# A change to a kernel

A Trainium2 kernel in raw Bass. Each change is traced through the code before it is run; then its result is given, and at the end why.

## The inputs

From the reference program:

~~~python
kernel_name = 'mk_xattn_ffn_d2_seqx_r4_b0ce83'
~~~

The reference program's inputs, by name, type and shape:

~~~text
x: float32 [16, 128, 256]
ctx_768: float32 [16, 128, 192]
L0_xattn_ln1_g: float32 [256]
L0_xattn_ln1_b: float32 [256]
L0_xattn_ln2_g: float32 [192]
L0_xattn_ln2_b: float32 [192]
L0_xattn_Wq: float32 [256, 256]
L0_xattn_bq: float32 [256]
L0_xattn_Wk: float32 [192, 256]
L0_xattn_bk: float32 [256]
L0_xattn_Wv: float32 [192, 256]
L0_xattn_bv: float32 [256]
L0_xattn_Wo: float32 [256, 256]
L0_xattn_bo: float32 [256]
L0_ffn_slot_init: float32 [64, 256]
L0_ffn_slot_scale: float32 [64, 1]
L0_ffn_w1: float32 [128, 512]
L0_ffn_b1: float32 [128]
L0_ffn_w2: float32 [64, 128]
L0_ffn_b2: float32 [64]
L0_ffn_gru_wih: float32 [768, 256]
L0_ffn_gru_whh: float32 [768, 256]
L0_ffn_gru_bih: float32 [768]
L0_ffn_gru_bhh: float32 [768]
L0_ffn_wv: float32 [256, 256]
L0_ffn_bv: float32 [256]
L0_ffn_wo: float32 [256, 256]
L0_ffn_bo: float32 [256]
L0_ffn_tau: float32 [1]
L1_xattn_Wq: float32 [256, 256]
L1_xattn_bq: float32 [256]
L1_xattn_Wk: float32 [192, 256]
L1_xattn_bk: float32 [256]
L1_xattn_Wv: float32 [192, 256]
L1_xattn_bv: float32 [256]
L1_xattn_W1: float32 [256, 512]
L1_xattn_b1: float32 [512]
L1_xattn_W2: float32 [512, 256]
L1_xattn_b2: float32 [256]
L1_ffn_gate_w: float32 [8, 256]
L1_ffn_w13_weight: float32 [8, 1024, 256]
L1_ffn_w2_weight: float32 [8, 256, 512]
~~~

## The kernel

This version passes the check below. Parts that the changes do not touch are left out, as marked.

~~~python
from contextlib import ExitStack
import numpy as np
import concourse.bass as bass
from concourse import mybir
F32 = mybir.dt.float32
ALU = mybir.AluOpType
ACT = mybir.ActivationFunctionType
AXX = mybir.AxisListType.X
P = 128
B, S, D = 16, 128, 256
DC = 192
KD = D // P
GB = 4
GT = GB * S
NG = B // GB
NSLOT, TOPK = 64, 8
NH, HD = 16, 16
HT8 = P // HD
H1 = 2 * D
NE, INTER = 8, 512
NGRP, NPICK = 4, 2
ROW = D + NE
NT = B * S * NPICK // P + NE - 1
EPS = 1e-5
NEG = -3.0e38
def columns(parts):
    at, out = 0, {}
    for name, n in parts:
        out[name] = (at, n)
        at += n
    return out, at
KEEP, KEEP_N = columns([
# ... lines 33 to 36 left out
    ("aW1", KD * H1), ("aW2", H1 // P * D), ("gate", KD * NE),
    ("upper", P), ("col_no", P), ("before_group", NGRP * NGRP), ("before_expert", NE * NE), ("tile_start", B), ("tile_no", NT), ("tile_first", NT), ("expert_no", NE),
])
KEEP_A = KEEP["w1"][0]
FOLD, FOLD_N = columns([
    ("WqT", KD * D), ("WkT", KD * D), ("Wq", KD * D), ("Wo", KD * D), ("WvT", KD * D), ("Wv", KD * D),
    ("whh", KD * 3 * D), ("fwv", KD * D), ("fwoT", KD * D), ("slots", KD * NSLOT),
])
ROWS, ROWS_N = columns([
    ("bo", D), ("slot_scale", NSLOT), ("b2", NSLOT), ("tau", 1), ("fbo", D), ("abv", D), ("ab2", D),
])
def build(nc, x_d, ctx_d, ctxT_d, keep_d, fold_d, rows_d, experts_d, xh_d, out_d):
    with ExitStack() as stack:
        def sb(name, shape, dt=F32):
            return stack.enter_context(nc.sbuf_tensor(name, shape, dt))
        def sem(name):
            return stack.enter_context(nc.semaphore(name))
        ps = stack.enter_context(nc.psum_tensor("ps", [P, 8, 512], F32))
        EXP_N = KD * 2 * INTER + INTER // P * D
        experts = sb("experts", [P, NE * EXP_N])
        carve_at = [NE // 2 * EXP_N]
        def carve(n):
            at = carve_at[0]
            carve_at[0] += n
            assert carve_at[0] <= NE * EXP_N
            return experts[:, at:at + n]
        keep = sb("keep", [P, KEEP_N])
        rows = sb("rows", [P, ROWS_N])
        ring = sb("ring", [P, 6 * 1024])
        def kept(name, t=1):
            at, n = KEEP[name]
            v = keep[:, at:at + n]
            return v.rearrange("p (t n) -> p t n", t=t) if t > 1 else v
        def fold(name, t=KD):
            at, n = FOLD[name]
            return ring[:, at:at + n].rearrange("p (t n) -> p t n", t=t)
        def row(name):
            at, n = ROWS[name]
            return rows[:, at:at + n]
        assert FOLD_N <= 6 * 1024
        ident, ones = kept("ident"), kept("ones")
        qk = sb("qk", [P, KD, D])
        vo = sb("vo", [P, KD, D])
        vo_row = sb("vo_row", [P, D])
        q_col = sb("q_col", [P, KD])
        u_col = sb("u_col", [P, KD])
        w_col = sb("w_col", [P, KD])
        spread = sb("spread", [P, 2 * KD, P])
        slots = sb("slots", [P, KD, NSLOT])
        slot_mean = sb("slot_mean", [P, KD])
        b1_col = sb("b1_col", [P, 1])
        inv_tau = sb("inv_tau", [P, 1])
        b_rz = sb("b_rz", [P, 6])
        gh = sb("gh", [P, 6, NSLOT])
        fvo = sb("fvo", [P, KD, D])
        fvo_row = sb("fvo_row", [P, D])
        a, b, c, d, e, f, XT0, X0, XH0 = (carve(1024) for _ in range(9))
        KT, Q1, YT = (carve(1024).rearrange("p (t n) -> p t n", t=KD) for _ in range(3))
        X0, XH0 = (v.rearrange("p (t n) -> p t n", t=GB) for v in (X0, XH0))
        X1, XH3, X4, XH4 = (sb(t, [P, GB, D]) for t in ("X1", "XH3", "X4", "XH4"))
        V1 = sb("V1", [P, GB, 2, D])
        spare_hf = sb("HF", [P, H1 // P * GT])
        spare_ot = sb("OT", [P, KD * GT])
        def split(v, t):
            return v.rearrange("p (t n) -> p t n", t=t)
        HF, OT, xT0 = split(spare_hf[:, :], H1 // P), split(spare_ot[:, :], KD), split(XT0, KD)
        xT1 = sb("xT1", [P, KD, GT])
        C = split(a[:, 0:GB * DC], GB)
        CH, CT, Q, V = split(b, GB), split(c, KD), split(d, KD), split(e, GB)
        PR, PT = split(f[:, 0:512], GB), split(f[:, 512:1024], GB)
        HT = f[:, 0:512]
        LG, LK, EX, MK = (split(a[:, 256 * n:256 * n + 256], GB) for n in range(4))
        AL, RW = split(b[:, 0:256], GB), b[:, 256:512]
        AT = b[:, 512:1024].rearrange("p (h o n) -> p h o n", h=2, o=2)
        GI, NN = split(c[:, 0:512], KD), split(c[:, 512:1024], KD)
        RZ = split(d, 2)
        DF, SN = split(e[:, 0:512], KD), split(e[:, 512:1024], KD)
        SV = split(f[:, 512:1024], 2)
        KB = [split(ring[:, 1024 * n:1024 * n + 1024], HT8) for n in range(2)]
        PP = [split(ring[:, 1024 * n:1024 * n + 1024], HT8) for n in range(2, 4)]
        PQ = [split(ring[:, 1024 * n:1024 * n + 1024], HT8) for n in range(4, 6)]
        norms = ("xh", "ch", "xh2", "xh3", "xh4")
        stat = {m: sb(f"stat_{m}", [P, GB, 6]) for m in norms}
        mv = {m: sb(f"mv_{m}", [P, GB, 2]) for m in norms}
        var = {m: sb(f"var_{m}", [P, GB]) for m in norms}
        minus_half = sb("minus_half", [P, GB])
        mark = sb("mark", [P, 1])
        nm = sb("nm", [P, GB])
        sm = sb("sm", [P, GB])
        m8 = sb("m8", [P, GB, 8])
        mx = [sb(f"mx{n}", [P, HT8]) for n in range(2)]
        rc = [sb(f"rc{n}", [P, P]) for n in range(2)]
        gl = sb("gl", [P, B, NE])
        PICKS = NPICK * B
        BF16 = mybir.dt.bfloat16
        hot = ring[:, 0:PICKS * P // 2].bitcast(BF16).rearrange("p (k n) -> p k n", k=PICKS)
        hot_tile = ring[:, PICKS * P // 2:PICKS * P // 2 + PICKS * NT].bitcast(BF16).rearrange("p (k v t) -> p k v t", k=PICKS, v=2)
        cmp1, cmp2 = (V1[:, 2 * h:2 * h + 2, :, :].rearrange("p t o n -> p (t o n)") for h in range(2))
        spare = ([XH3[:, n // 2, n % 2 * P:(n % 2 + 1) * P] for n in range(2 * GB)]
                 + [ring[:, 4864 + P * n:4864 + P * (n + 1)] for n in range(2 * GB)])
        prob, masked, first, second, picked, sums, sums2, total, place, work = (v.rearrange("p (b e) -> p b e", b=B) for v in spare[:10])
        one_hot = ring[:, 4096:4096 + PICKS * NT // 2].bitcast(BF16).rearrange("p (k t) -> p k t", k=PICKS)
        g_top, r4, g_ok = (v[:, 0:B * NGRP].rearrange("p (b g) -> p b g", b=B) for v in spare[10:13])
        cols = spare[13]
        g_max, n_tiles, t_off, t_end, e_flt = cols[:, 0:B], cols[:, B:B + NE], cols[:, 24:32], cols[:, 32:40], cols[:, 40:40 + NT]
        pos = spare[14][:, 0:2 * B].rearrange("p (k b) -> p k b", k=2)
        w_sum = spare[14][:, 2 * B:3 * B]
        col_at, tile_at = (spare[14][:, n * B:(n + 2) * B] for n in (3, 5))
        hole = spare[15][:, NT:2 * NT]
        e_min = spare[15][:, 0:NT]
        at_i = sb("at_i", [P, PICKS], mybir.dt.int32)
        e_id = sb("e_id", [P, NT], mybir.dt.int32)
        blank = sb("blank", [P, ROW])
        tile_hot = sb("tile_hot", [P, NT, NE])
        row_no = sb("row_no", [P, NT + 2], mybir.dt.int32)
        row_w = [sb(f"row_w{u}", [P, 1]) for u in range(2)]
        row_w8 = [sb(f"row_w8{u}", [P, NE]) for u in range(2)]
        row_in, row_out = ([sb(f"{t}{u}", [P, 1], mybir.dt.int32) for u in range(2)] for t in ("row_in", "row_out"))
        at = KEEP["wih"][0]
        assert KEEP["aW2"][0] + KEEP["aW2"][1] - at >= 2 * (ROW + D + 2 * INTER)
        XI = [keep[:, at + ROW * n:at + ROW * (n + 1)] for n in range(2)]
        at += 2 * ROW
        XIT = [keep[:, at + D * n:at + D * n + D].rearrange("p (k n) -> p k n", k=KD) for n in range(2)]
        at += 2 * D
        HA = [keep[:, at + INTER * n:at + INTER * n + INTER] for n in range(2)]
        HAT = [keep[:, at + INTER * n:at + INTER * n + INTER].rearrange("p (k n) -> p k n", k=INTER // P) for n in range(2, 4)]
        YO = [spare_ot[:, D * n:D * n + D] for n in range(2)]
        keep_in, fold_in, rows_in = sem("keep_in"), sem("fold_in"), sem("rows_in")
        keep_in2 = sem("keep_in2")
        x_in, c_in, y_in, stored = (sem(t) for t in ("x_in", "c_in", "y_in", "stored"))
        names = ("xh ch ch_pad xT_ps xT cT_ps cT q_ps q v_ps v s_ps nm p pT_ps pT o_ps "
                 "xh2 xT2_ps xT2 h_ps h lg_ps top ex al aT_ps aT si_ps gi gx_ps rz rz_act n_pre n_act sn sv_ps sv fo_ps x2 "
                 "xh3 xb xT3_ps xT3 k_ps k v1_ps v1 q1_ps q1 f_ps f y_ps xh4 xT4_ps xT4 gl_ps gl "
                 "kb sc_ps sub exp pt_ps pt ot_ps ot")
        names += "".join(f" var_{m} rs_{m}" for m in norms)
        s = {n: sem("s_" + n) for n in names.split()}
        fold_ps, fold_ok = sem("fold_ps"), sem("fold_ok")
        v1_zero, half_set = sem("v1_zero"), sem("half_set")
        blank_set, hot_ok, placed = sem("blank_set"), sem("hot_ok"), sem("placed")
        early_in, late_in = ([sem(f"expert_in{n}") for n in range(h * NE // 2, (h + 1) * NE // 2)] for h in range(2))
        weights_ok, weights_in, asked = sem("weights_ok"), sem("weights_in"), sem("asked")
        g_diff, g_exp, picks, counted, routed = (sem(t) for t in ("g_diff", "g_exp", "picks", "counted", "routed"))
        xi_in = [sem(f"xi_in{u}") for u in range(2)]
        xt_ps, xt, gu_ps, silu, act_ok, ha_ps, ha, y_ps, y_ok, picked_ok, no_ok, turns, added = (
            sem("e_" + t) for t in ("xt_ps", "xt", "gu_ps", "silu", "act_ok", "ha_ps", "ha", "y_ps", "y_ok", "picked_ok", "no_ok", "turns", "added"))
        x_g = x_d.rearrange("(g b) p d -> g p b d", b=GB)
        c_g = ctx_d.rearrange("(g b) p d -> g p b d", b=GB)
        out_g, xh_g = (t.rearrange("(g b) p d -> g p b d", b=GB)
                       for t in (v[0:B * S, 0:D].rearrange("(b p) d -> b p d", b=B) for v in (out_d, xh_d)))
        LAST, UNITS = NG - 1, 2 * GB
        AHEAD = 4
        XT_PS, Y_PS = ps[:, 4, 0:D], [ps[:, 5 + u, 0:D] for u in range(2)]
        def tiles_of(eng, step):
            with eng.Fori(0, (NT - 3) // 2) as m:
                step(2 * m + 1, 1, m)
                step(2 * m + 2, 0, m + 1)
        def bank(k):
            return ps[:, k, :]
        def attend_bank(u):
            return 7 if u < UNITS - 1 else 0
        def halves(k):
            return ps[:, k:k + 2, :].rearrange("p t (h n) -> p (t h) n", h=2)
        block = stack.enter_context(nc.Block())
        @block.sync
        def _(sp):
            def rows_of(m):
                sp.wait_ge(s["al"], m)
                sp.dma_start(C, c_g[m]).then_inc(c_in, 16)
                sp.wait_ge(s["x2"], m)
                sp.dma_start(X0, x_g[m]).then_inc(x_in, 16)
            def context_of(m, first=False):
                if not first:
                    sp.wait_ge(s["v1_ps"], m)
                sp.dma_start(YT, ctxT_d[m]).then_inc(y_in, 16)
            sp.dma_start(X0, x_g[0]).then_inc(x_in, 16)
            sp.dma_start(C, c_g[0]).then_inc(c_in, 16)
            sp.dma_start(keep[:, 0:KEEP_A], keep_d[:, 0:KEEP_A]).then_inc(keep_in, 16)
            sp.dma_start(ring[:, 0:FOLD_N], fold_d).then_inc(fold_in, 16)
            sp.dma_start(rows[:, :], rows_d.partition_broadcast(P)).then_inc(rows_in, 16)
            sp.dma_start(keep[:, KEEP_A:KEEP_N], keep_d[:, KEEP_A:KEEP_N]).then_inc(keep_in2, 16)
            context_of(0, first=True)
            for n in range(NE // 2):
                sp.dma_start(experts[:, n * EXP_N:(n + 1) * EXP_N], experts_d[n]).then_inc(early_in[n], 16)
            with sp.Fori(0, LAST) as n:
                rows_of(n + 1)
                context_of(n + 1)
            sp.wait_ge(s["x2"], NG)
            for n in range(NE // 2):
                if n == NE // 2 - 2:
                    sp.wait_ge(s["q1_ps"], NG)
                if n == NE // 2 - 1:
                    sp.wait_ge(s["sc_ps"], UNITS * NG)
                sp.dma_start(experts[:, (NE // 2 + n) * EXP_N:(NE // 2 + n + 1) * EXP_N], experts_d[NE // 2 + n]).then_inc(late_in[n], 16)
            sp.wait_ge(weights_ok, 2)
            sp.dma_start(xh_d[0:B * S, D:ROW].rearrange("(b p) e -> p b e", b=B), prob).then_inc(weights_in, 16)
            sp.wait_ge(added, 16 * NT)
        @block.gpsimd
        def _(pool):
            def root(n, name):
                pool.wait_ge(s["var_" + name], n + 1)
                pool.tensor_tensor(var[name][:, :], var[name][:, :], minus_half[:, :], ALU.pow).then_inc(s["rs_" + name], 1)
            def roots_in(m):
                root(m, "xh")
                pool.memset(CH[:, :, DC:D], 0.0).then_inc(s["ch_pad"], 1)
                root(m, "ch")
            def spread_keys(n, u):
                bb, t = u // 2, u % 2
                if u == 0:
                    pool.wait_ge(s["k"], n + 1)
                if u >= 2:
                    pool.wait_ge(s["sc_ps"], UNITS * n + u - 1)
                pool.tensor_tensor(KB[u % 2], KT[:, t, bb * S:(bb + 1) * S].unsqueeze(1).broadcast_to([P, HT8, S]),
                                   kept("head_mask").unsqueeze(2).broadcast_to([P, HT8, S]), ALU.mult).then_inc(s["kb"], 1)
            def add_bias(n):
                pool.wait_ge(s["xh3"], n + 1)
                pool.tensor_tensor(X1[:, :, :], X1[:, :, :],
                                   row("ab2").unsqueeze(1).broadcast_to([P, GB, D]), ALU.add).then_inc(s["xb"], 1)
            pool.memset(minus_half[:, :], -0.5).then_inc(half_set, 1)
            pool.wait_ge(half_set, 1)
# ... lines 256 to 277 left out
            def fetch(t, u):
                if not isinstance(t, int) or t >= 2:
                    pool.wait_ge(picked_ok, t - 1)
                    pool.wait_ge(xt_ps, t - 1)
                    pool.sem_inc(asked, 1)
                pool.indirect_dma_start(out=XI[u], out_offset=None, in_=xh_d,
                                        in_offset=bass.IndirectOffsetOnAxis(ap=row_in[u][:, 0:1], axis=0)).then_inc(xi_in[u], 16)
# ... lines 285 to 305 left out
        def _(act):
            def rows_turned(m):
                act.wait_ge(s["xT_ps"], m + 1)
                act.copy(xT0, ps[:, 0:2, :]).then_inc(s["xT"], 1)
            def context_turned(m):
                act.wait_ge(s["cT_ps"], m + 1)
                act.copy(CT[:, 0, :], bank(2))
                act.copy(CT[:, 1, :], bank(7)).then_inc(s["cT"], 1)
            def query(m):
                act.wait_ge(s["q_ps"], m + 1)
                for t in range(KD):
                    ins = act.activation(Q[:, t, :], bank(1 + t), ACT.Identity, bias=q_col[:, t:t + 1], scale=kept("ln2_g")[:, t:t + 1])
                ins.then_inc(s["q"], 1)
            def exp_scores(m):
                act.wait_ge(s["nm"], m + 1)
                for t in range(GB):
                    ins = act.activation(PR[:, t, :], bank(2)[:, t * S:(t + 1) * S], ACT.Exp, bias=nm[:, t:t + 1],
                                         scale=float(D) ** -0.5, accum_out=sm[:, t:t + 1])
                ins.then_inc(s["p"], 1)
            def probs_turned(m):
                act.wait_ge(s["pT_ps"], m + 1)
                act.copy(PT, split(bank(2), GB)).then_inc(s["pT"], 1)
            def rows2_turned(m):
                act.wait_ge(s["xT2_ps"], m + 1)
                act.copy(xT0[:, 0, :], bank(2))
                act.copy(xT0[:, 1, :], bank(0)).then_inc(s["xT2"], 1)
            def hidden(m):
                act.wait_ge(s["h_ps"], m + 1)
                act.activation(HT, bank(1), ACT.Gelu, bias=b1_col[:, 0:1], scale=1.0).then_inc(s["h"], 1)
            def exp_logits(m):
                act.wait_ge(s["top"], m + 1)
                for t in range(GB):
                    ins = act.activation(EX[:, t, :], LG[:, t, :], ACT.Exp, bias=nm[:, t:t + 1], scale=inv_tau[:, 0:1])
                ins.then_inc(s["ex"], 1)
            def shares_turned(m):
                act.wait_ge(s["aT_ps"], m + 1)
                for o in range(2):
                    ins = act.activation(AT[:, :, o, :], bank(0)[:, 0:2 * P].rearrange("p (h n) -> p h n", h=2),
                                         ACT.Copy, scale=kept("half_mask")[:, o:o + 1])
                ins.then_inc(s["aT"], 1)
            def gates(m):
                act.wait_ge(s["rz"], m + 1)
                act.activation(RZ, RZ, ACT.Sigmoid).then_inc(s["rz_act"], 1)
            def candidate(m):
                act.wait_ge(s["n_pre"], m + 1)
                for t in range(KD):
                    ins = act.activation(NN[:, t, :], NN[:, t, :], ACT.Tanh, bias=kept("bih")[:, 4 + t:5 + t], scale=1.0)
                ins.then_inc(s["n_act"], 1)
            def key(n):
                act.wait_ge(s["k_ps"], n + 1)
                for k in range(KD):
                    ins = act.activation(KT[:, k, :], bank(5 + k), ACT.Identity, bias=kept("abk")[:, k:k + 1], scale=1.0)
                ins.then_inc(s["k"], 1)
            def rows3_turned(n):
                act.wait_ge(s["xT3_ps"], n + 1)
                act.copy(xT0, ps[:, 1:3, :]).then_inc(s["xT3"], 1)
            def query1(n):
                act.wait_ge(s["q1_ps"], n + 1)
                for t in range(KD):
                    ins = act.activation(Q1[:, t, :], bank(3 + t), ACT.Identity, bias=kept("abq")[:, t:t + 1], scale=1.0)
                ins.then_inc(s["q1"], 1)
            def exp1(n, u):
                act.wait_ge(s["sub"], UNITS * n + u + 1)
                act.activation(PP[u % 2], PP[u % 2], ACT.Exp, scale=float(HD) ** -0.5).then_inc(s["exp"], 1)
            def probs1_turned(n, u):
                act.wait_ge(s["pt_ps"], UNITS * n + u + 1)
                if u >= 2:
                    act.wait_ge(s["ot_ps"], UNITS * n + u - 1)
                act.copy(PQ[u % 2], ps[:, 5:7, :].rearrange("p t (h n) -> p (t h) n", h=4)).then_inc(s["pt"], 1)
            def hidden1(n):
                for m in range(H1 // P):
                    act.wait_ge(s["f_ps"], H1 // P * n + m + 1)
                    ins = act.activation(HF[:, m, :], bank(3 + m), ACT.Relu, bias=kept("ab1")[:, m:m + 1], scale=1.0)
                ins.then_inc(s["f"], 1)
            def rows4_turned(n):
                act.wait_ge(s["xT4_ps"], n + 1)
                act.copy(xT1[:, :, :], ps[:, 3:5, :]).then_inc(s["xT4"], 1)
            def gate_logits(n):
                act.wait_ge(s["gl_ps"], n + 1)
                act.copy(gl[:, bass.ds(n * GB, GB), :], split(bank(7)[:, 0:GB * NE], GB)).then_inc(s["gl"], 1)
            def exp_gate(lo, hi):
                act.wait_ge(g_diff, 1 if hi < B else 2)
                act.activation(prob[:, lo:hi], prob[:, lo:hi], ACT.Exp).then_inc(g_exp, 1)
            def store(n):
                act.wait_ge(s["xh4"], n + 1)
                act.dma_start(out_g[n], X4[:, :, :]).then_inc(stored, 16)
                act.dma_start(xh_g[n], XH4[:, :, :]).then_inc(stored, 16)
# ... lines 393 to 401 left out
            probs_turned(0)
            act.wait_ge(keep_in2, 16)
            key(0)
            rows2_turned(0)
# ... lines 406 to 455 left out
            def turned(t, u):
                act.wait_ge(xt_ps, t + 1)
                act.copy(XIT[u], XT_PS.rearrange("p (k n) -> p k n", k=KD)).then_inc(xt, 1)
            def gate(t, u):
                act.wait_ge(gu_ps, t + 1)
                act.activation(HA[u], ps[:, 2 * u, :], ACT.Silu).then_inc(silu, 1)
            def answer(t, u):
                act.wait_ge(y_ps, t + 1)
                act.wait_ge(turns, t + 1)
                act.copy(YO[u], Y_PS[u]).then_inc(y_ok, 1)
            def step(t, u, half):
                turned(t + 2, u)
                gate(t + 1, 1 - u)
                answer(t - 1, 1 - u)
# ... lines 470 to 479 left out
        def _(pe):
            def mm(out, pairs):
                for k, (w, m) in enumerate(pairs):
                    ins = pe.matmul(out, w, m, start=(k == 0), stop=(k == len(pairs) - 1))
                return ins
            def turn(out, t):
                return pe.transpose(out, t, ident)
            def turn_rows(src, banks):
                for k, o in enumerate(banks):
                    for t in range(GB):
                        ins = turn(bank(o)[:, t * S:(t + 1) * S], src[:, t, k * P:(k + 1) * P])
                return ins
            def turn_x(m):
                pe.wait_ge(s["xh"], m + 1)
                turn_rows(XH0, (0, 1)).then_inc(s["xT_ps"], 1)
            def turn_context(m):
                pe.wait_ge(s["xT"], m + 1)
                pe.wait_ge(s["ch"], m + 1)
                pe.wait_ge(s["ch_pad"], m + 1)
                turn_rows(CH, (2, 7)).then_inc(s["cT_ps"], 1)
            def query(m):
                pe.wait_ge(s["xT"], m + 1)
                pe.wait_ge(s["cT"], m + 1)
                for h in range(KD):
                    ins = mm(bank(1 + h), [(qk[:, k, h * P:(h + 1) * P], xT0[:, k, :]) for k in range(KD)])
                ins.then_inc(s["q_ps"], 1)
            def value(m):
                pe.wait_ge(s["q"], m + 1)
                for t in range(GB):
                    ins = mm(halves(0)[:, t, :], [(CT[:, k, t * S:(t + 1) * S], vo[:, k, :]) for k in range(KD)])
                ins.then_inc(s["v_ps"], 1)
            def score(m):
                pe.wait_ge(s["q"], m + 1)
                for t in range(GB):
                    tok = slice(t * S, (t + 1) * S)
                    ins = mm(bank(2)[:, tok], [(Q[:, k, tok], CT[:, k, tok]) for k in range(KD)])
                ins.then_inc(s["s_ps"], 1)
            def turn_probs(m):
                pe.wait_ge(s["p"], m + 1)
                for t in range(GB):
                    ins = turn(bank(2)[:, t * S:(t + 1) * S], PR[:, t, :])
                ins.then_inc(s["pT_ps"], 1)
            def attend(m):
                pe.wait_ge(s["pT"], m + 1)
                pe.wait_ge(s["v"], m + 1)
                for t in range(GB):
                    ins = mm(halves(0)[:, t, :], [(PT[:, t, :], V[:, t, :])])
                ins.then_inc(s["o_ps"], 1)
            def turn_x2(m):
                pe.wait_ge(s["xh2"], m + 1)
                turn_rows(XH0, (2, 0)).then_inc(s["xT2_ps"], 1)
            def hidden(m):
                pe.wait_ge(s["xT2"], m + 1)
                mm(bank(1), [(w1[:, k, :], xT0[:, k, :]) for k in range(KD)]).then_inc(s["h_ps"], 1)
            def logits(m):
                pe.wait_ge(s["h"], m + 1)
                for t in range(GB):
                    ins = mm(bank(2)[:, t * NSLOT:(t + 1) * NSLOT], [(HT[:, t * S:(t + 1) * S], kept("w2"))])
                ins.then_inc(s["lg_ps"], 1)
# ... lines 539 to 556 left out
            def slot_values(m):
                pe.wait_ge(s["sn"], m + 1)
                for h in range(2):
                    ins = mm(bank(0)[:, h * D:(h + 1) * D], [(SN[:, k, h * P:(h + 1) * P], fvo[:, k, :]) for k in range(KD)])
                ins.then_inc(s["sv_ps"], 1)
            def slot_outputs(m):
                pe.wait_ge(s["sv"], m + 1)
                for t in range(GB):
                    ins = mm(halves(1)[:, t, :], [(AT[:, t // 2, t % 2, :], SV[:, t // 2, :])])
                ins.then_inc(s["fo_ps"], 1)
            def key(n):
                pe.wait_ge(y_in, 16 * (n + 1))
                for h in range(KD):
                    ins = mm(bank(5 + h), [(kept("aWk", KD)[:, k, h * P:(h + 1) * P], YT[:, k, :]) for k in range(KD)])
                ins.then_inc(s["k_ps"], 1)
            def turn_x3(n):
                pe.wait_ge(s["xh3"], n + 1)
                turn_rows(XH3, (1, 2)).then_inc(s["xT3_ps"], 1)
            def value1(n):
                pe.wait_ge(s["k"], n + 1)
                for t in range(GB):
                    ins = mm(halves(5)[:, t, :], [(YT[:, k, t * S:(t + 1) * S], kept("aWv", KD)[:, k, :]) for k in range(KD)])
                ins.then_inc(s["v1_ps"], 1)
            def query1(n):
                pe.wait_ge(s["xT3"], n + 1)
                for h in range(KD):
                    ins = mm(bank(3 + h), [(kept("aWq", KD)[:, k, h * P:(h + 1) * P], xT0[:, k, :]) for k in range(KD)])
                ins.then_inc(s["q1_ps"], 1)
# ... lines 585 to 620 left out
            def outputs1(n, half):
                if not half:
                    pe.wait_ge(s["f"], n + 1)
                for t in (2 * half, 2 * half + 1):
                    ins = mm(halves(3)[:, t, :], [(HF[:, k, t * S:(t + 1) * S], kept("aW2", H1 // P)[:, k, :]) for k in range(H1 // P)])
                if half:
                    ins.then_inc(s["y_ps"], 1)
            def turn_x4(n):
                pe.wait_ge(s["xh4"], n + 1)
                turn_rows(XH4, (3, 4)).then_inc(s["xT4_ps"], 1)
            def gate_logits(n):
                pe.wait_ge(s["xT4"], n + 1)
                for t in range(GB):
                    ins = mm(bank(7)[:, t * NE:(t + 1) * NE], [(xT1[:, k, t * S:(t + 1) * S], kept("gate", KD)[:, k, :]) for k in range(KD)])
                ins.then_inc(s["gl_ps"], 1)
            w1 = kept("w1", 4)
# ... lines 637 to 654 left out
            query(0)
            pe.wait_ge(keep_in2, 16)
            mm(ps[:, 6, 0:1], [(w1[:, 2 + k, :], slot_mean[:, k:k + 1]) for k in range(KD)])
            mm(ps[:, 3, 0:D], [(spread[:, 2 + k, :], fold("fwoT")[:, k, :]) for k in range(KD)]).then_inc(fold_ps, 1)
# ... lines 659 to 741 left out
            mm(ps[:, 1, 0:B * NE], [(ones, flat)]).then_inc(counted, 1)
            for k in range(PICKS):
                if k % B == 0:
                    pe.wait_ge(hot_ok, k // B + 1)
                ins = pe.matmul(ps[:, 2, 0:2 * NT], hot[:, k, :], hot_tile[:, k, :, :].rearrange("p v t -> p (v t)"), start=(k == 0), stop=(k == PICKS - 1))
            ins.then_inc(placed, 1)
            for n in range(NE // 2):
# ... lines 749 to 766 left out
            def turn_act(t, u):
                pe.wait_ge(act_ok, t + 1)
                for k in range(INTER // P):
                    ins = turn(ps[:, 7, k * P:(k + 1) * P], HA[u][:, k * P:(k + 1) * P])
                ins.then_inc(ha_ps, 1)
# ... lines 772 to 779 left out
            def step(t, u, half):
                turn_in(t + 2, u, half + 1)
                gate_up(t + 1, 1 - u)
                down(t - 1, 1 - u)
                turn_act(t, u)
# ... lines 785 to 798 left out
        def _(dve):
# ... lines 800 to 808 left out
            def norm(n, src, out, width, name):
                dve.wait_ge(s["rs_" + name], n + 1)
                for t in range(GB):
                    ins = dve.tensor_scalar(out[:, t, 0:width], src[:, t, 0:width], mv[name][:, t, 0:1], var[name][:, t:t + 1],
                                            ALU.subtract, ALU.mult)
                ins.then_inc(s[name], 1)
# ... lines 815 to 822 left out
            def value(m):
                dve.wait_ge(s["v_ps"], m + 1)
                dve.tensor_tensor(V, halves(0), vo_row[:, :].unsqueeze(1).broadcast_to([P, GB, D]), ALU.add).then_inc(s["v"], 1)
            def most(m):
                dve.wait_ge(s["s_ps"], m + 1)
                dve.tensor_reduce(nm[:, :], split(bank(2), GB), AXX, ALU.max)
                settle()
                dve.tensor_scalar(nm[:, :], nm[:, :], -float(D) ** -0.5, None, ALU.mult).then_inc(s["nm"], 1)
            def over_sum(m):
                dve.wait_ge(s["p"], m + 1)
                dve.reciprocal(sm[:, :], sm[:, :])
                settle()
            def add_attention(m):
                dve.wait_ge(s["o_ps"], m + 1)
                for t in range(GB):
                    dve.scalar_tensor_tensor(X0[:, t, :], halves(0)[:, t, :], sm[:, t:t + 1], X0[:, t, :], ALU.mult, ALU.add)
            def top(m):
                dve.wait_ge(s["lg_ps"], m + 1)
                dve.tensor_tensor(LG, split(bank(2)[:, 0:GB * NSLOT], GB), row("b2").unsqueeze(1).broadcast_to([P, GB, NSLOT]), ALU.add)
                settle()
                for t in range(GB):
# ... lines 844 to 847 left out
                dve.tensor_scalar(nm[:, :], m8[:, :, 0], inv_tau[:, 0:1], -1.0, ALU.mult, ALU.mult).then_inc(s["top"], 1)
                settle()
                dve.tensor_tensor(MK, LK, LG, ALU.is_lt)
            def shares(m):
# ... lines 852 to 858 left out
                settle()
                dve.tensor_tensor(AL, EX, sm[:, :].unsqueeze(2).broadcast_to([P, GB, NSLOT]), ALU.mult).then_inc(s["al"], 1)
            def slot_inputs(m):
                dve.wait_ge(s["si_ps"], m + 1)
# ... lines 863 to 865 left out
                settle()
                dve.tensor_tensor(GI, split(bank(1), KD), RW.unsqueeze(1).broadcast_to([P, KD, 256]), ALU.mult).then_inc(s["gi"], 1)
            def per_batch(v):
                return v.rearrange("p (t n) -> p t n", t=GB)
            def for_batches(v):
                return v.unsqueeze(1).broadcast_to([P, GB, NSLOT])
            def gates(m):
                dve.wait_ge(s["gx_ps"], m + 1)
# ... lines 874 to 878 left out
            def candidate(m):
                dve.wait_ge(s["rz_act"], m + 1)
                for k in range(KD):
                    dve.tensor_tensor(per_batch(NN[:, k, :]), per_batch(RZ[:, 0, k * 256:(k + 1) * 256]), for_batches(gh[:, 4 + k, :]), ALU.mult)
                settle()
                dve.tensor_tensor(NN, NN, split(bank(1), KD), ALU.add).then_inc(s["n_pre"], 1)
            def new_slots(m):
                dve.wait_ge(s["n_act"], m + 1)
                for k in range(KD):
                    dve.tensor_tensor(per_batch(DF[:, k, :]), for_batches(slots[:, k, :]), per_batch(NN[:, k, :]), ALU.subtract)
                settle()
                dve.tensor_tensor(DF, DF, split(RZ[:, 1, :], KD), ALU.mult)
                settle()
                dve.tensor_tensor(SN, DF, NN, ALU.add).then_inc(s["sn"], 1)
            def slot_values(m):
                dve.wait_ge(s["sv_ps"], m + 1)
                dve.tensor_tensor(SV, split(bank(0), 2), fvo_row[:, :].unsqueeze(1).broadcast_to([P, 2, D]), ALU.add).then_inc(s["sv"], 1)
            def add_slots(m):
                dve.wait_ge(s["fo_ps"], m + 1)
                dve.tensor_tensor(X1[:, :, :], X0, halves(1), ALU.add).then_inc(s["x2"], 1)
# ... lines 899 to 906 left out
            def shift(n, u, at=3):
                sc = ps[:, at:at + 2, :].rearrange("p t (h n) -> p (t h) n", h=4)
                dve.wait_ge(s["sc_ps"], UNITS * n + u + 1)
                dve.tensor_reduce(mx[u % 2][:, :], sc, AXX, ALU.max)
                settle()
                if u >= 2:
                    dve.wait_ge(s["pt_ps"], UNITS * n + u - 1)
                dve.tensor_tensor(PP[u % 2], sc, mx[u % 2][:, :].unsqueeze(2).broadcast_to([P, HT8, S]), ALU.subtract).then_inc(s["sub"], 1)
            def divide(n, u):
                bb, t = u // 2, u % 2
                dve.wait_ge(s["ot_ps"], UNITS * n + u + 1)
                o = attend_bank(u)
                dve.reciprocal(rc[u % 2][:, :], bank(o)[:, S:2 * S])
                settle()
                dve.tensor_tensor(OT[:, t, bb * S:(bb + 1) * S], bank(o)[:, 0:S], rc[u % 2][:, :], ALU.mult).then_inc(s["ot"], 1)
            def add_outputs(n):
                dve.wait_ge(s["xb"], n + 1)
                dve.wait_ge(stored, 32 * (n + 1))
                dve.wait_ge(s["y_ps"], n + 1)
                dve.tensor_tensor(X4[:, :, :], X1[:, :, :], halves(3), ALU.add)
            def route(lo, hi):
                n_b, part = hi - lo, lambda v: v[:, lo:hi]
                over = lambda v: part(v).unsqueeze(2).broadcast_to([P, n_b, NE])
                in_groups = lambda v: part(v).rearrange("p b (g e) -> p b g e", g=NGRP)
                def ranks(v, n, before, out):
                    one, two_ = (t[:, 0:n_b * n * n].rearrange("p (b e o) -> p b e o", b=n_b, e=n) for t in (cmp1, cmp2))
                    other, own = part(v).unsqueeze(2).broadcast_to([P, n_b, n, n]), part(v).unsqueeze(3).broadcast_to([P, n_b, n, n])
                    dve.tensor_tensor(one, other, own, ALU.is_gt)
                    dve.tensor_tensor(two_, other, own, ALU.is_equal)
                    settle()
                    dve.tensor_tensor(two_, two_, kept(before, n).unsqueeze(1).broadcast_to([P, n_b, n, n]), ALU.mult)
                    settle()
                    dve.tensor_tensor(one, one, two_, ALU.add)
                    settle()
                    dve.tensor_reduce(part(out), one, AXX, ALU.add)
                    settle()
                dve.wait_ge(s["gl"], hi // GB)
                dve.tensor_reduce(part(g_max), part(gl), AXX, ALU.max)
                settle()
                dve.tensor_tensor(part(prob), part(gl), over(g_max), ALU.subtract).then_inc(g_diff, 1)
                dve.wait_ge(g_exp, 1 if hi < B else 2)
                dve.tensor_reduce(part(g_max), part(prob), AXX, ALU.add)
                settle()
                dve.reciprocal(part(g_max), part(g_max))
                settle()
                dve.tensor_tensor(part(prob), part(prob), over(g_max), ALU.mult)
                settle()
                dve.tensor_reduce(part(g_top), in_groups(prob), AXX, ALU.max)
                settle()
                ranks(g_top, NGRP, "before_group", r4)
                dve.tensor_scalar(part(g_ok), part(r4), float(NPICK), None, ALU.is_lt)
                settle()
                dve.tensor_tensor(in_groups(masked), in_groups(prob), part(g_ok).unsqueeze(3).broadcast_to([P, n_b, NGRP, NE // NGRP]), ALU.mult)
                settle()
                ranks(masked, NE, "before_expert", work)
                dve.tensor_scalar(part(picked), part(work), float(NPICK), None, ALU.is_lt).then_inc(picks, 1)
                dve.tensor_scalar(part(first), part(work), 0.0, None, ALU.is_equal)
                dve.tensor_scalar(part(second), part(work), 1.0, None, ALU.is_equal)
                settle()
                dve.tensor_tensor(part(prob), part(masked), part(picked), ALU.mult)
                settle()
                dve.tensor_reduce(part(w_sum), part(prob), AXX, ALU.add)
                settle()
                dve.reciprocal(part(w_sum), part(w_sum))
                settle()
                dve.tensor_tensor(part(prob), part(prob), over(w_sum), ALU.mult).then_inc(weights_ok, 1)
            norm_in(0)
            dve.wait_ge(rows_in, 16)
            dve.wait_ge(fold_in, 16)
            dve.wait_ge(keep_in, 16)
            dve.tensor_tensor(slots[:, :, :], fold("slots"), row("slot_scale").unsqueeze(1).broadcast_to([P, KD, NSLOT]), ALU.mult)
            dve.tensor_scalar(inv_tau[:, :], row("tau"), -1.0, None, ALU.mult)
            dve.tensor_copy(b_rz[:, :], kept("bhh"))
            settle()
            dve.tensor_tensor(inv_tau[:, :], inv_tau[:, :], row("tau"), ALU.max)
            settle()
            dve.tensor_scalar(inv_tau[:, :], inv_tau[:, :], 0.1, None, ALU.add)
            settle()
            dve.tensor_reduce(slot_mean[:, :], slots[:, :, :], AXX, ALU.add)
            dve.reciprocal(inv_tau[:, :], inv_tau[:, :])
            dve.tensor_tensor(b_rz[:, 0:4], b_rz[:, 0:4], kept("bih")[:, 0:4], ALU.add)
            settle()
            dve.tensor_scalar(slot_mean[:, :], slot_mean[:, :], 1.0 / NSLOT, None, ALU.mult)
            dve.wait_ge(fold_ps, 1)
            dve.tensor_tensor(u_col[:, :], ps[:, 5, 0:KD], kept("bq"), ALU.add)
            dve.tensor_tensor(w_col[:, :], ps[:, 5, 2:2 + KD], kept("bv"), ALU.add)
            settle()
            for k in range(KD):
                dve.tensor_scalar(spread[:, k, :], ones, w_col[:, k:k + 1], None, ALU.mult)
                dve.tensor_scalar(spread[:, 2 + k, :], ones, kept("fbv")[:, k:k + 1], None, ALU.mult)
            settle()
            dve.tensor_copy(mark[:, :], w_col[:, 0:1]).then_inc(fold_ok, 1)
            for m in range(KD):
                dve.tensor_scalar(qk[:, m, :], ps[:, 3, m * D:(m + 1) * D], kept("ln1_g")[:, m:m + 1], None, ALU.mult)
                dve.tensor_scalar(vo[:, m, :], ps[:, 4, m * D:(m + 1) * D], kept("ln2_g")[:, m:m + 1], None, ALU.mult)
            dve.tensor_copy(fvo[:, :, :], split(ps[:, 6, :], KD))
            dve.wait_ge(fold_ps, 2)
            dve.tensor_tensor(q_col[:, :], ps[:, 7, 0:KD], kept("ln2_g"), ALU.mult)
            dve.tensor_tensor(vo_row[:, :], ps[:, 0, 0:D], row("bo"), ALU.add)
            settle()
            dve.tensor_copy(mark[:, :], w_col[:, 0:1]).then_inc(fold_ok, 1)
            value(0)
            most(0)
            dve.wait_ge(fold_ps, 4)
            dve.tensor_tensor(b1_col[:, :], ps[:, 6, 0:1], kept("b1"), ALU.add)
            dve.tensor_tensor(fvo_row[:, :], ps[:, 3, 0:D], row("fbo"), ALU.add)
            dve.tensor_tensor(gh[:, :, :], ps[:, 4, 0:6 * NSLOT].rearrange("p (m n) -> p m n", m=6),
                              b_rz[:, :].unsqueeze(2).broadcast_to([P, 6, NSLOT]), ALU.add)
            settle()
            dve.tensor_copy(mark[:, :], w_col[:, 0:1]).then_inc(fold_ok, 1)
            over_sum(0)
            add_attention(0)
            settle()
            spread_of(X0, D, "xh2")
            norm(0, X0, XH0, D, "xh2")
            top(0)
            shares(0)
            slot_inputs(0)
            gates(0)
            candidate(0)
            new_slots(0)
            slot_values(0)
            add_slots(0)
            settle()
            spread_of(X1, D, "xh3")
            norm(0, X1, XH3, D, "xh3")
            with dve.Fori(0, LAST) as n:
                norm_in(n + 1, lambda: value1(n))
                shift(n, 0)
                shift(n, 1)
                most(n + 1)
                value(n + 1)
                shift(n, 2)
                divide(n, 0)
                over_sum(n + 1)
                shift(n, 3)
                add_attention(n + 1)
                divide(n, 1)
                settle()
                spread_of(X0, D, "xh2")
                shift(n, 4)
                norm(n + 1, X0, XH0, D, "xh2")
                divide(n, 2)
                shift(n, 5)
                divide(n, 3)
                shift(n, 6)
                divide(n, 4)
                shift(n, 7)
                top(n + 1)
                divide(n, 5)
                divide(n, 6)
                divide(n, 7)
                shares(n + 1)
                slot_inputs(n + 1)
                gates(n + 1)
                candidate(n + 1)
                new_slots(n + 1)
                add_outputs(n)
                slot_values(n + 1)
                settle()
                spread_of(X4, D, "xh4")
                add_slots(n + 1)
                settle()
                spread_of(X1, D, "xh3")
                norm(n, X4, XH4, D, "xh4")
                norm(n + 1, X1, XH3, D, "xh3")
            value1(LAST)
            for u in range(UNITS):
                shift(LAST, u, 0 if u % 2 else 3)
                if u >= 2:
                    divide(LAST, u - 2)
            divide(LAST, UNITS - 2)
            divide(LAST, UNITS - 1)
            route(0, B - GB)
            add_outputs(LAST)
            settle()
            spread_of(X4, D, "xh4")
            norm(LAST, X4, XH4, D, "xh4")
            route(B - GB, B)
            dve.wait_ge(counted, 1)
            dve.tensor_copy(total, ps[:, 1, 0:B * NE].rearrange("p (b e) -> p b e", b=B))
            settle()
            here, there, step = total, sums, 1
            while step < B:
                dve.tensor_copy(there[:, 0:step, :], here[:, 0:step, :])
                dve.tensor_tensor(there[:, step:B, :], here[:, step:B, :], here[:, 0:B - step, :], ALU.add)
                settle()
                here, there, step = there, (sums2 if there is sums else sums), 2 * step
            c816 = cmp1[:, 0:NE * B].rearrange("p (e t) -> p e t", e=NE)
            dve.tensor_tensor(c816, here[:, B - 1, :].unsqueeze(2).broadcast_to([P, NE, B]),
                              kept("tile_start").unsqueeze(1).broadcast_to([P, NE, B]), ALU.is_gt)
            settle()
            dve.tensor_reduce(n_tiles, c816, AXX, ALU.add)
            settle()
            c88 = cmp1[:, 0:NE * NE].rearrange("p (e o) -> p e o", e=NE)
            dve.tensor_tensor(c88, kept("before_expert", NE), n_tiles.unsqueeze(1).broadcast_to([P, NE, NE]), ALU.mult)
            settle()
            dve.tensor_reduce(t_off, c88, AXX, ALU.add)
            settle()
            dve.tensor_tensor(t_end, t_off, n_tiles, ALU.add)
            dve.tensor_scalar(t_off, t_off, float(P), None, ALU.mult)
            settle()
            ct8 = cmp1[:, 0:NT * NE].rearrange("p (t e) -> p t e", t=NT)
            dve.tensor_tensor(ct8, t_end.unsqueeze(1).broadcast_to([P, NT, NE]), kept("tile_no").unsqueeze(2).broadcast_to([P, NT, NE]), ALU.is_le)
            dve.tensor_tensor(place, here, total, ALU.subtract)
            settle()
            dve.tensor_reduce(e_flt, ct8, AXX, ALU.add)
            dve.tensor_tensor(place, place, ps[:, 0, 0:B * NE].rearrange("p (b e) -> p b e", b=B), ALU.add)
            settle()
            dve.tensor_scalar(e_id[:, :], e_flt, float(NE - 1), None, ALU.min)
            dve.tensor_scalar(e_min, e_flt, float(NE - 1), None, ALU.min)
            dve.tensor_tensor(place, place, t_off.unsqueeze(1).broadcast_to([P, B, NE]), ALU.add)
            settle()
            for k, which in enumerate((first, second)):
                dve.tensor_tensor(work, place, which, ALU.mult)
                settle()
                dve.tensor_reduce(pos[:, k, :], work, AXX, ALU.add)
                settle()
            at = pos.rearrange("p k b -> p (k b)")
            dve.tensor_copy(at_i[:, :], at)
            settle()
            dve.tensor_scalar(at_i[:, :], at_i[:, :], P - 1, None, ALU.bitwise_and)
            settle()
            dve.tensor_copy(col_at, at_i[:, :])
            settle()
            dve.tensor_tensor(tile_at, at, col_at, ALU.subtract)
            settle()
            dve.tensor_tensor(one_hot, kept("tile_first").unsqueeze(1).broadcast_to([P, PICKS, NT]),
                              tile_at.unsqueeze(2).broadcast_to([P, PICKS, NT]), ALU.is_equal)
            settle()
            dve.tensor_scalar(hot_tile[:, :, 0, :], one_hot, kept("row_next"), None, ALU.mult)
            for k in range(NPICK):
                of_k = slice(k * B, (k + 1) * B)
                dve.tensor_tensor(hot_tile[:, of_k, 1, :], one_hot[:, of_k, :], kept("tile_start").unsqueeze(2).broadcast_to([P, B, NT]), ALU.mult)
            settle()
            for k in range(NPICK):
                dve.tensor_tensor(hot[:, k * B:(k + 1) * B, :], kept("col_no").unsqueeze(1).broadcast_to([P, B, P]),
                                  col_at[:, k * B:(k + 1) * B].unsqueeze(2).broadcast_to([P, B, P]), ALU.is_equal).then_inc(hot_ok, 1)
            dve.tensor_tensor(tile_hot[:, :, :], e_min.unsqueeze(2).broadcast_to([P, NT, NE]),
                              kept("expert_no").unsqueeze(1).broadcast_to([P, NT, NE]), ALU.is_equal)
            dve.memset(row_no[:, NT:NT + 2], 0)
            dve.wait_ge(placed, 1)
            dve.tensor_scalar(hole, ps[:, 2, 0:NT], 0.0, kept("hole_row"), ALU.is_equal, ALU.mult)
            settle()
            dve.scalar_tensor_tensor(hole, ps[:, 2, 0:NT], -1.0, hole, ALU.add, ALU.add)
            settle()
            dve.tensor_tensor(row_no[:, 0:NT], hole, ps[:, 2, NT:2 * NT], ALU.add)
            settle()
            dve.tensor_copy(row_in[0][:, :], row_no[:, 0:1])
            dve.tensor_copy(row_in[1][:, :], row_no[:, 1:2])
            settle()
            dve.tensor_copy(mark[:, :], w_sum[:, 0:1]).then_inc(routed, 1)
            def pick(t, u, half):
                dve.wait_ge(xi_in[u], 16 * (half + 1))
                dve.tensor_tensor(row_w8[u][:, :], tile_hot[:, bass.ds(t, 1), :].rearrange("p t e -> p (t e)"), XI[u][:, D:ROW], ALU.mult)
                dve.tensor_copy(row_in[u][:, :], row_no[:, bass.ds(t + 2, 1)])
                settle()
                dve.tensor_reduce(row_w[u][:, :], row_w8[u][:, :], AXX, ALU.add).then_inc(picked_ok, 1)
            def gated(t, u):
                dve.wait_ge(silu, t + 1)
                dve.wait_ge(picked_ok, t + 1)
                dve.scalar_tensor_tensor(HA[u], HA[u], row_w[u][:, 0:1], ps[:, 2 * u + 1, :], ALU.mult, ALU.mult).then_inc(act_ok, 1)
            def turned(t, u):
                dve.wait_ge(ha_ps, t + 1)
                dve.tensor_copy(HAT[u], ps[:, 7, :].rearrange("p (k n) -> p k n", k=INTER // P)).then_inc(ha, 1)
            def number(t, u):
                dve.wait_ge(turns, t + 1)
                dve.tensor_copy(row_out[u][:, :], row_no[:, bass.ds(t, 1)]).then_inc(no_ok, 1)
            def step(t, u, half):
                pick(t + 2, u, half + 1)
                gated(t + 1, 1 - u)
                turned(t, u)
                number(t - 1, 1 - u)
            pick(0, 0, 0)
            pick(1, 1, 0)
            gated(0, 0)
            pick(2, 0, 1)
            gated(1, 1)
            turned(0, 0)
            tiles_of(dve, step)
            gated(NT - 1, 0)
            for t in range(NT - 3, NT):
                if t > NT - 3:
                    turned(t, t % 2)
                number(t, t % 2)
def packed(parts, width, arrays):
    out = np.zeros((P, width), np.float32)
    for name, (at, n) in parts.items():
        out[:, at:at + n] = np.reshape(arrays[name], (P, n))
    return out
def tiles(w):
    k = -(-w.shape[0] // P)
    full = np.zeros((k * P, w.shape[1]), w.dtype)
    full[:w.shape[0]] = w
    return full.reshape(k, P, w.shape[1]).transpose(1, 0, 2)
def wide(w, n):
    full = np.zeros((w.shape[0], n), w.dtype)
    full[:, :w.shape[1]] = w
    return full
def kernel(**inputs):
    import concourse.bacc as bacc
    from concourse.bass_utils import run_bass_kernel_spmd
    v = {k: np.asarray(a) for k, a in inputs.items()}
    A, Fn, L, M = (lambda n: v["L0_xattn_" + n]), (lambda n: v["L0_ffn_" + n]), (lambda n: v["L1_xattn_" + n]), (lambda n: v["L1_ffn_" + n])
    col = lambda w: tiles(w.reshape(-1, 1))[:, :, 0]
    half = np.zeros((P, 2, 32), np.float32)
    half[:, 0, :HD] = 1
    half[:, 1, HD:] = 1
    keep = packed(KEEP, KEEP_N, {
        "ident": np.eye(P, dtype=np.float32), "ones": np.ones((P, P), np.float32), "ones_half": half,
        "head_mask": np.kron(np.eye(HT8, dtype=np.float32), np.ones((HD, 1), np.float32)),
        "half_mask": np.kron(np.eye(2, dtype=np.float32), np.ones((NSLOT, 1), np.float32)),
        "w1": tiles(Fn("w1").T), "w2": Fn("w2").T, "wih": tiles(Fn("gru_wih").T),
        "aWq": tiles(L("Wq")), "aWk": tiles(L("Wk")), "aWv": tiles(L("Wv")), "aW1": tiles(L("W1")), "aW2": tiles(L("W2")),
        "gate": tiles(M("gate_w").T),
        "upper": np.triu(np.ones((P, P), np.float32), 1),
        "before_group": np.tile(np.tril(np.ones((NGRP, NGRP), np.float32), -1).reshape(1, -1), (P, 1)),
        "before_expert": np.tile(np.tril(np.ones((NE, NE), np.float32), -1).reshape(1, -1), (P, 1)),
        "tile_start": np.tile(P * np.arange(B, dtype=np.float32), (P, 1)), "tile_no": np.tile(np.arange(NT, dtype=np.float32), (P, 1)),
        "expert_no": np.tile(np.arange(NE, dtype=np.float32), (P, 1)),
        "col_no": np.tile(np.arange(P, dtype=np.float32), (P, 1)), "tile_first": np.tile(P * np.arange(NT, dtype=np.float32), (P, 1)),
        "row_next": 1 + np.arange(P, dtype=np.float32), "hole_row": B * S + 1 + np.arange(P, dtype=np.float32),
        "ln1_g": col(A("ln1_g")), "ln1_b": col(A("ln1_b")), "ln2_g": col(A("ln2_g")), "ln2_b": col(A("ln2_b")),
        "bq": col(A("bq")), "bv": col(A("bv")), "b1": col(Fn("b1")), "bih": col(Fn("gru_bih")), "bhh": col(Fn("gru_bhh")),
        "fbv": col(Fn("bv")), "abq": col(L("bq")), "abk": col(L("bk")), "ab1": col(L("b1")),
    })
    fold = packed(FOLD, FOLD_N, {
        "WqT": tiles(A("Wq").T), "WkT": tiles(wide(A("Wk").T, D)), "Wq": tiles(A("Wq")), "Wo": tiles(A("Wo")),
        "WvT": tiles(wide(A("Wv").T, D)), "Wv": tiles(A("Wv")), "whh": tiles(Fn("gru_whh").T),
        "fwv": tiles(Fn("wv")), "fwoT": tiles(Fn("wo").T), "slots": tiles(Fn("slot_init").T),
    })
    rows = np.zeros((ROWS_N,), np.float32)
    for name, a in (("bo", A("bo")), ("slot_scale", Fn("slot_scale")), ("b2", Fn("b2")), ("tau", Fn("tau")),
                    ("fbo", Fn("bo")), ("abv", L("bv")), ("ab2", L("b2"))):
        at, n = ROWS[name]
        rows[at:at + n] = a.reshape(-1)
    ctx = v["ctx_768"]
# ... lines 1244 to 1250 left out
    for name, a in arrays.items():
        a = np.ascontiguousarray(a)
        feed["in_" + name] = a
        args.append(nc.dram_tensor("in_" + name, a.shape, mybir.dt.from_np(a.dtype), kind="ExternalInput").ap())
    out = nc.dram_tensor("out_x", (B * S + P, D), F32, kind="ExternalOutput").ap()
    scratch = [nc.dram_tensor(name, shape, F32, kind="Internal").ap()
# ... lines 1257 to 1261 left out
~~~

## The check

Each version is built for the chip and then run in the instruction-level simulator with its race detector on. The run must end, and the outputs must be finite and agree with the reference within bounds. A version can fail by a data race, a semaphore race, a deadlock, NaN or inf, wrong values, a read of memory that it has not written, or a refusal by the build. The simulator fills memory that was never written with NaN and refuses most reads of bytes that still belong to an earlier tile. The race detector takes semaphore waits and drains, with what follows from them, as order. Queue order serves between TensorE's matmuls and transposes, except in the row-tile case below; on another engine it does not order a compute instruction's write after an earlier compute instruction's read, whatever the distance. It also counts as data races, when nothing orders them, two engines on one PSUM bank and 32-partition quadrant, reads included; two matmuls from different row tiles of one tiling mode into one bank and quadrant; and two Pool instructions in which different Q7 cores both read or both write the same 16 partitions, the cores being counted from each operand's start partition. A wait on an engine's compute instruction covers its earlier compute instructions. Most reads of SBUF or PSUM bytes last written under another tensor's name are refused, padding included.

## Change 1, to the kernel above

~~~diff
--- before.py
+++ after.py
@@ -141,7 +141,10 @@
         g_max, n_tiles, t_off, t_end, e_flt = cols[:, 0:B], cols[:, B:B + NE], cols[:, 24:32], cols[:, 32:40], cols[:, 40:40 + NT]
         pos = spare[14][:, 0:2 * B].rearrange("p (k b) -> p k b", k=2)
         w_sum = spare[14][:, 2 * B:3 * B]
-        col_at, tile_at = (spare[14][:, n * B:(n + 2) * B] for n in (3, 5))
+        col_at, tile_at = (spare[14][:, n * B:(n + 1) * B].bitcast(BF16) for n in (3, 4))
+        tile_first16 = sb("tile_first16", [P, NT], BF16)
+        col_no16 = sb("col_no16", [P, P], BF16)
+        tile_start16 = sb("tile_start16", [P, B], BF16)
         hole = spare[15][:, NT:2 * NT]
         e_min = spare[15][:, 0:NT]
         at_i = sb("at_i", [P, PICKS], mybir.dt.int32)
@@ -1005,6 +1008,9 @@
             dve.tensor_tensor(vo_row[:, :], ps[:, 0, 0:D], row("bo"), ALU.add)
             settle()
             dve.tensor_copy(mark[:, :], w_col[:, 0:1]).then_inc(fold_ok, 1)
+            dve.wait_ge(keep_in2, 16)
+            for to, name in ((tile_first16, "tile_first"), (tile_start16, "tile_start"), (col_no16, "col_no")):
+                dve.tensor_copy(to[:, :], kept(name))
             value(0)
             most(0)
             dve.wait_ge(fold_ps, 4)
@@ -1131,16 +1137,16 @@
             settle()
             dve.tensor_tensor(tile_at, at, col_at, ALU.subtract)
             settle()
-            dve.tensor_tensor(one_hot, kept("tile_first").unsqueeze(1).broadcast_to([P, PICKS, NT]),
+            dve.tensor_tensor(one_hot, tile_first16[:, :].unsqueeze(1).broadcast_to([P, PICKS, NT]),
                               tile_at.unsqueeze(2).broadcast_to([P, PICKS, NT]), ALU.is_equal)
             settle()
             dve.tensor_scalar(hot_tile[:, :, 0, :], one_hot, kept("row_next"), None, ALU.mult)
             for k in range(NPICK):
                 of_k = slice(k * B, (k + 1) * B)
-                dve.tensor_tensor(hot_tile[:, of_k, 1, :], one_hot[:, of_k, :], kept("tile_start").unsqueeze(2).broadcast_to([P, B, NT]), ALU.mult)
+                dve.tensor_tensor(hot_tile[:, of_k, 1, :], one_hot[:, of_k, :], tile_start16[:, :].unsqueeze(2).broadcast_to([P, B, NT]), ALU.mult)
             settle()
             for k in range(NPICK):
-                dve.tensor_tensor(hot[:, k * B:(k + 1) * B, :], kept("col_no").unsqueeze(1).broadcast_to([P, B, P]),
+                dve.tensor_tensor(hot[:, k * B:(k + 1) * B, :], col_no16[:, :].unsqueeze(1).broadcast_to([P, B, P]),
                                   col_at[:, k * B:(k + 1) * B].unsqueeze(2).broadcast_to([P, B, P]), ALU.is_equal).then_inc(hot_ok, 1)
             dve.tensor_tensor(tile_hot[:, :, :], e_min.unsqueeze(2).broadcast_to([P, NT, NE]),
                               kept("expert_no").unsqueeze(1).broadcast_to([P, NT, NE]), ALU.is_equal)
~~~

### Trace

1. The hunks, in order.
   - Hunk 1: `col_at, tile_at` become bf16 bitcasts of `spare[14]` columns 48:64 and 64:80. Three new SBUF tensors appear: `tile_first16` [128, 39], `col_no16` [128, 128], `tile_start16` [128, 16], all bf16.
   - Hunk 2: on the Vector queue, `dve.wait_ge(keep_in2, 16)` and three `tensor_copy` casts out of `keep`, before `value(0)`.
   - Hunk 3: `one_hot`, half 1 of `hot_tile`, and `hot` read the bf16 copies in place of `kept(...)`.

2. Bitcast views. B = 16 and PICKS = 32. Columns 48:64 are 16 fp32 words, or 64 bytes, which is 32 bf16 elements; 64:80 gives 32 more. `pos` holds 0:32 and `w_sum` holds 32:48, so nothing overlaps. The slice `col_at[:, k * B:(k + 1) * B]` takes 0:16 and 16:32, both inside the view. `ring` remains the tensor's name, and both views are written (`tensor_copy(col_at, at_i)`, then `tensor_tensor(tile_at, at, col_at)`) before they are read. The views start on 4-byte words. This part is sound.

3. Are the values exact in bf16, which carries 8 significant bits? `col_at` is the position AND 127, so 0..127 fits. `tile_at` is 128·j with j at most 38, six significant bits. `tile_first` is 128·j up to 4864, `tile_start` 128·b up to 1920, and `col_no` 0..127. The subtraction runs in fp32 internally and only its exact result is rounded. Equality is therefore unchanged, and each one-hot product is exact. No wrong value arises here.

4. Operand legality. Mixed dtypes in `tensor_tensor` already occur in `one_hot[:, of_k, :]` (bf16) times fp32 `kept("tile_start")`. The new operands are SBUF, bf16, with broadcast steps of zero, and no reduction gets a bf16 output. The casts from fp32 and int32 to bf16 are plain copies. Nothing is refused on these grounds.

5. The new wait. Could `keep_in2` be late or circular? The sync queue issues X0, C, keep, ring, rows and then `keep[:, KEEP_A:KEEP_N]` with no wait before it, so 16 arrives whatever the Vector engine does. Only that one DMA increments `keep_in2`. PE is at `query(0)` or at its own `keep_in2` wait, and both make progress. No cycle and no ambiguous increment appears.

6. Do the copies read the right bytes? `col_no`, `tile_start` and `tile_first` stand after `aW2` in `KEEP`, behind `w1`, so they arrive with the second DMA, and the added wait covers it. The later reuse of `keep` from `wih` through `aW2` does not reach them. The three destinations are written once, and the route reads follow many `settle()` calls. The body of `settle` is left out; its calls between dependent Vector instructions show its role. The neighbours `copy mark` and `value(0)` touch other bytes.

7. Order in hunk 3: `settle()` stands between `tile_at` and `one_hot`, between `one_hot` and `hot_tile`, and before `hot`. `hot_ok` still increments once per k, and PE waits for 1 and 2. That closes the ordering question.

8. Space, in bytes per partition. EXP_N is 2048 + 1024 = 3072, so `experts` is 98304. The names and shapes packed in `kernel` give KEEP_N: 906 up to `w2`, 1536 for `wih`, 1536 for `aWq/aWk/aWv`, 2048 for `aW1/aW2`, 454 from `gate` to `expert_no`, and 37 small columns, in all 6517, or 26068 bytes. `rows` is 4612 and `ring` 24576. Sum: 153560.

9. Continuing: `qk` to `fvo_row` is 8192 + 2048 + 512 + 1536 + 64 = 12352. `X1, XH3, X4, XH4, V1, HF, OT, xT1` take 16384 + 8192 + 8192 + 4096 + 4096 = 40960. Statistics through `gl` take 2500. `at_i` to `row_out` take 128 + 156 + 1056 + 1248 + 164 + 8 + 64 + 16 = 2840. The total before the change is 212212.

10. The Trainium skill's SBUF page gives 224 KiB active less 16 KiB of descriptor scratch, about 208 KiB, or 212992. The old kernel leaves 780 bytes unpadded. The new tensors add 78 + 256 + 32 = 366 raw, giving 212578, which fits by 414.

11. Does padding alter that? `tile_first16` has 78 bytes, so a dense layout would put the int32 `at_i`, allocated after the three new tensors, 2 bytes past a word. The same page says that an operand must start at a multiple of its element size and that such an access is refused. Some rounding is thus required.

12. With rounding to 32 bytes: `q_col/u_col/w_col` add 72, `slot_mean` 24, `b1_col` and `inv_tau` 56, `b_rz` 8, `var` 80, `minus_half`, `nm`, `sm` 48, `mark` 28, `e_id` 4, `row_no` 28, `row_w` 56, `row_in/row_out` 112, `rows` 28, `keep` 12. That is 556, so the old total is 212768, which fits with 224 left and agrees with a passing kernel. The new tensors need 96 + 256 + 32 = 384, for 213152, which is 160 bytes over.

13. Rounding only to 4 bytes would give 212580 and fit. The printed lines do not show which rounding the allocator uses for raw tensors. The 32-byte granularity is the one documented for pooled tiles.

14. Weighing: values, order, waits and operand forms all close. The only open fault is capacity, which would be met at the `sb(...)` allocations before anything runs. Dense packing breaks alignment, 32-byte rounding overflows by 160 bytes, and only word rounding fits. The forecast leans to a build refusal for lack of space. Should it pass, the riskiest access is the early read of `kept("col_no")`, closed by `dve.wait_ge(keep_in2, 16)`.

Verdict before the run: the build refuses it (chance of passing: 42 in 100).

### Result

The version was refused by the build.

~~~text
AssertionError: ran out of SBUF while allocating tensor row_no (dt.int32[128, 41]); need 164B, have 128B (base=229216, top=229344)
  line 1264, in kernel: build(nc, *args, *scratch, out)
  line 154, in build: row_no = sb("row_no", [P, NT + 2], mybir.dt.int32)
  line 51, in sb: return stack.enter_context(nc.sbuf_tensor(name, shape, dt))
~~~

## Trying a fix

Steps 12 and 14 found it: the 384 rounded bytes of `tile_first16`, `col_no16` and `tile_start16` leave 128 where `row_no` needs 164. Its followers need space too, so all three copies move into the idle `ring` columns 4720:4812, between `one_hot` and `spare[8]`.

~~~diff
--- before.py
+++ after.py
@@ -143,7 +143,7 @@
         w_sum = spare[14][:, 2 * B:3 * B]
         col_at, tile_at = (spare[14][:, n * B:(n + 1) * B].bitcast(BF16) for n in (3, 4))
-        tile_first16 = sb("tile_first16", [P, NT], BF16)
-        col_no16 = sb("col_no16", [P, P], BF16)
-        tile_start16 = sb("tile_start16", [P, B], BF16)
+        col_no16 = ring[:, 4720:4784].bitcast(BF16)
+        tile_first16 = ring[:, 4784:4804].bitcast(BF16)[:, 0:NT]
+        tile_start16 = ring[:, 4804:4812].bitcast(BF16)
         hole = spare[15][:, NT:2 * NT]
         e_min = spare[15][:, 0:NT]
@@ -1009,7 +1009,4 @@
             settle()
             dve.tensor_copy(mark[:, :], w_col[:, 0:1]).then_inc(fold_ok, 1)
-            dve.wait_ge(keep_in2, 16)
-            for to, name in ((tile_first16, "tile_first"), (tile_start16, "tile_start"), (col_no16, "col_no")):
-                dve.tensor_copy(to[:, :], kept(name))
             value(0)
             most(0)
@@ -1090,4 +1087,7 @@
             norm(LAST, X4, XH4, D, "xh4")
             route(B - GB, B)
+            dve.wait_ge(keep_in2, 16)
+            for to, name in ((tile_first16, "tile_first"), (tile_start16, "tile_start"), (col_no16, "col_no")):
+                dve.tensor_copy(to[:, :], kept(name))
             dve.wait_ge(counted, 1)
             dve.tensor_copy(total, ps[:, 1, 0:B * NE].rearrange("p (b e) -> p b e", b=B))
~~~

No SBUF tensor is added, so the space total returns to that of the passing kernel. The columns belong to `PQ[0]` until its last attention read; `divide(LAST, UNITS - 2)` waits for that, and the moved copies come later. `one_hot` ends at 4720 and `spare[8]` starts at 4864. Several `settle()` calls precede the readers. The remaining risk is a use of the gap in left-out lines, which is unlikely. Chance of passing: 90 in 100.

The patched version passed the check.

The run confirms that moving the three copies makes the version build and pass; the patched version was not run on a chip. The patch cures the fault for the check. It gives up the early place of the casts, which now stand before `dve.wait_ge(counted, 1)`; the moved `keep_in2` wait was not tested alone. That left-out lines spare the gap was a guess. By the printed lines, `ring` columns 3296:4096 would serve too.

## Why change 1 failed

The rule is capacity: the SBUF tensors held at once, with their rounding, must fit below the top that the allocator has. The message gives that top exactly, while the Trainium skill's SBUF page gives the usable space as about 208 KiB. Before the change, the tail from `row_no` to `row_out` took 448 rounded bytes of 512 free, so 64 to spare protected these lines; with the change the shortage is 320.

On a chip. The build refuses this version, so no program exists and nothing reaches a chip.

The trace in hindsight. Step 12 decided it: 32-byte rounding overflows, and the cause is the real one.

False margins, all from taking 212992 as the room. The trace's rounded sum puts 212704 bytes below `row_no`; against base 229216 and top 229344 the room is 212832, 160 less.
- Step 10: "leaves 780 bytes" is 620; "fits by 414" is 254.
- Step 12: "224 left" is 64; "160 bytes over" is 320.
- Step 14 repeats "overflows by 160 bytes"; it is 320.

The other sums recount correctly. Step 14's "only word rounding fits" is too narrow: against the 212992 that the trace uses, rounding to 8 bytes (212632) or 16 bytes (212768) would fit too. Step 13 left the rounding open; the base, a multiple of 32 as such rounding asks, now supports 32 without proving it. Step 6 rested on the left-out `settle`. The patched version moves the casts later, so its pass does not test the early place that step 6 judged.

To carry over. When a change adds small SBUF tensors to a nearly full kernel, add up every allocation with its rounding, up to the last one, and do not take the approximate 208 KiB as an exact limit.
